# A change to a kernel

A Trainium2 kernel in Tile. Each change is traced through the code before it is run; then its result is given, and at the end why.

## The inputs

From the reference program:

~~~python
kernel_name = 'mk_prb_d2_jaxref_r4_730af6'
~~~

The reference program's inputs, by name, type and shape:

~~~text
L0_attn_x: float32 [1, 4096, 256]
L0_attn_W_q: float32 [256, 256]
L0_attn_W_k: float32 [256, 256]
L0_attn_W_v: float32 [256, 256]
L0_attn_W_g: float32 [256, 256]
L0_attn_W_o: float32 [256, 256]
L0_attn_log_decay: float32 [256]
L0_ffn_expert_sel: float32 [16, 256]
L0_ffn_keys: float32 [16, 256, 128]
L0_ffn_values: float32 [16, 128, 256]
L1_attn_Wg: float32 [4, 256, 256]
L1_attn_bg: float32 [4, 256]
L1_attn_Wv: float32 [4, 256, 256]
L1_attn_bv: float32 [4, 256]
L1_attn_Wd: float32 [4, 256, 256]
L1_attn_bd: float32 [4, 256]
L1_attn_gate_W: float32 [256, 4]
L1_ffn_gate_w: float32 [8, 256]
L1_ffn_gate_b: float32 [8]
L1_ffn_expert_bias: float32 [8]
L1_ffn_w1: float32 [8, 256, 1024]
L1_ffn_b1: float32 [8, 1024]
L1_ffn_w2: float32 [8, 1024, 256]
L1_ffn_b2: float32 [8, 256]
~~~

## The kernel

This version passes the check below.

~~~python
from contextlib import ExitStack
import numpy as np
import concourse.bass as bass
import concourse.tile as tile
from concourse import mybir
from concourse._compat import with_exitstack
from concourse.masks import make_identity, make_upper_triangular
F32 = mybir.dt.float32
I32 = mybir.dt.int32
AF = mybir.ActivationFunctionType
ALU = mybir.AluOpType
AX = mybir.AxisListType
P = 128
T, D = 4096, 256
DC = D // P
CHUNK = 32
TB = 512
NB = T // TB
NT = TB // P
NTT = T // P
E0, H0 = 16, 128
EG = 4
SG = 2
M = 4
E1, FF = 8, 1024
FC = FF // P
SL = 256
SN = SL // P
NS = (T + E1 * (SL - 1)) // SL
NG = M + E1
EPS = 1e-5
@with_exitstack
def tile_two_layers(
    ctx: ExitStack,
    tc: tile.TileContext,
    x: bass.AP,
    w_qkgvo: bass.AP,
    log_decay: bass.AP,
    e_sel: bass.AP,
    e_keys: bass.AP,
    e_vals: bass.AP,
    w_scan: bass.AP,
    b_scan: bass.AP,
    w_gate: bass.AP,
    gate_b: bass.AP,
    expert_bias: bass.AP,
    w1: bass.AP,
    b1: bass.AP,
    w2: bass.AP,
    b2: bass.AP,
    out: bass.AP,
):
    nc = tc.nc
    const = ctx.enter_context(tc.tile_pool(name="const", bufs=1))
    dram = ctx.enter_context(tc.tile_pool(name="dram", bufs=1, space=bass.MemoryType.DRAM))
    res = ctx.enter_context(tc.tile_pool(name="res", bufs=1))
    small = ctx.enter_context(tc.tile_pool(name="small", bufs=3))
    ident = const.tile([P, P], F32, name="ident")
    make_identity(nc, ident)
    before = const.tile([P, P], F32, name="before")
    make_upper_triangular(nc, before, val=1.0, diag=False)
    ones = const.tile([P, P], F32, name="ones")
    nc.gpsimd.memset(ones, 1.0)
    eps = const.tile([P, 1], F32, name="eps")
    nc.gpsimd.memset(eps, EPS)
    xs = [res.tile([P, NT, D], F32, name=f"x_{b}") for b in range(NB)]
    def load_x(b):
        nc.sync.dma_start(out=xs[b], in_=x[b * TB : (b + 1) * TB, :].rearrange("(n p) d -> p n d", p=P))
    load_x(0)
    dec = const.tile([P, 1], F32, name="dec")
    nc.sync.dma_start(out=dec, in_=log_decay[0:1, 0:1].broadcast_to([P, 1]))
    nc.scalar.activation(dec, dec, AF.Sigmoid)
    step = const.tile([P, P], F32, name="step")
    nc.vector.tensor_scalar(step, ones, dec, None, ALU.mult)
    nc.vector.memset(step.rearrange("p (g c) -> p g c", c=CHUNK)[:, :, 0:1], 0.0)
    mask = const.tile([P, P], F32, name="mask")
    nc.vector.tensor_tensor_scan(mask, step, ident, 0.0, ALU.mult, ALU.add)
    xn1T = [res.tile([P, DC, TB], F32, name=f"xn1T_{b}") for b in range(NB)]
    mean1 = res.tile([P, NTT, 2], F32, name="mean1")
    rstd1 = res.tile([P, NTT], F32, name="rstd1")
    logits = res.tile([P, NTT, NG], F32, name="logits")
    sel_d = [dram.tile([E0, TB], F32, name=f"sel_d_{b}") for b in range(NB)]
    comb_d = dram.tile([M, T], F32, name="comb_d")
    xs_d = dram.tile([NS * SL, D], F32, name="xs_d")
    ys_d = dram.tile([NS * SL, D], F32, name="ys_d")
    def layernorm(xt, xn, mv, rstd):
        st = small.tile([P, NT, nc.vector.BN_STATS_DIM], F32, name="st")
        for n in range(NT):
            nc.vector.bn_stats(st[:, n, :], xt[:, n, :])
            nc.vector.bn_aggr(mv[:, n, :], st[:, n, :])
        sd = small.tile([P, NT], F32, name="sd")
        nc.scalar.activation(sd, mv[:, :, 1], AF.Sqrt, bias=eps)
        nc.vector.reciprocal(rstd, sd)
        for n in range(NT):
            nc.vector.tensor_scalar(
                xn[:, n, :], xt[:, n, :], mv[:, n, 0:1], rstd[:, n : n + 1], ALU.subtract, ALU.mult
            )
    def transposed(ps, dst, src):
        for c in range(DC):
            pt = ps.tile([P, TB], F32, name="pt", tag="ps")
            for n in range(NT):
                nc.tensor.transpose(pt[:, n * P : (n + 1) * P], src[:, n, c * P : (c + 1) * P], ident)
            nc.scalar.copy(dst[:, c, :], pt)
    w_scan_sb = const.tile([P, 3, M, DC, D], F32, name="w_scan_sb")
    bs = const.tile([P, 3, M, DC], F32, name="bs")
    with ExitStack() as l0:
        wp = l0.enter_context(tc.tile_pool(name="w0", bufs=1))
        wk = l0.enter_context(tc.tile_pool(name="work0", bufs=1))
        ps = l0.enter_context(tc.tile_pool(name="ps0", bufs=4, space=bass.MemoryType.PSUM))
        pacc = l0.enter_context(tc.tile_pool(name="pacc", bufs=4, space=bass.MemoryType.PSUM))
        es = wp.tile([P, DC, E0], F32, name="es")
        nc.sync.dma_start(out=es, in_=e_sel)
        w5 = []
        for i in range(5):
            w = wp.tile([P, DC, D], F32, name=f"w5_{i}")
            nc.sync.dma_start(out=w, in_=w_qkgvo[i])
            w5.append(w)
        wq, wkk, wg, wv, wo = w5
        load_x(1)
        keys, vals = [], []
        for g in range(E0 // EG):
            k = wp.tile([P, EG, DC, H0], F32, name=f"keys_{g}")
            nc.sync.dma_start(out=k, in_=e_keys[:, g * EG : (g + 1) * EG])
            keys.append(k)
            v = wp.tile([P, EG, D], F32, name=f"vals_{g}")
            nc.sync.dma_start(out=v, in_=e_vals[:, g * EG : (g + 1) * EG])
            vals.append(v)
        gate_w_sb = const.tile([P, DC, NG], F32, name="gate_w_sb")
        nc.sync.dma_start(out=gate_w_sb, in_=w_gate)
        gbias = const.tile([P, 2, E1], F32, name="gbias")
        nc.sync.dma_start(out=gbias[:, 0, :], in_=gate_b.broadcast_to([P, E1]))
        nc.sync.dma_start(out=gbias[:, 1, :], in_=expert_bias.broadcast_to([P, E1]))
        def load_late():
            nc.gpsimd.dma_start(out=w_scan_sb, in_=w_scan)
            nc.gpsimd.dma_start(out=bs, in_=b_scan)
            zero = wk.tile([P, D], F32, name="zero")
            nc.gpsimd.memset(zero, 0.0)
            nc.gpsimd.dma_start(
                out=xs_d.rearrange("(r p) d -> p r d", p=P),
                in_=zero.unsqueeze(1).broadcast_to([P, NS * SN, D]),
            )
        def norm0(b):
            xn = wk.tile([P, NT, D], F32, name=f"xn_{b}", tag="xn", bufs=2)
            mv = small.tile([P, NT, 2], F32, name="mv")
            rstd = small.tile([P, NT], F32, name="rstd")
            layernorm(xs[b], xn, mv, rstd)
            xnT = wk.tile([P, DC, TB], F32, name=f"xnT_{b}", tag="xnT", bufs=2)
            transposed(ps, xnT, xn)
            for n in range(NT):
                nc.gpsimd.tensor_add(xs[b][:, n, :], xs[b][:, n, :], xn[:, n, :])
            psel = ps.tile([P, TB], F32, name=f"psel_{b}", tag="ps")
            for c in range(DC):
                nc.tensor.matmul(psel[:E0, :], es[:, c, :], xnT[:, c, :], start=(c == 0), stop=(c == DC - 1))
            sel = wk.tile([E0, TB], F32, name=f"sel_{b}", tag="sel", bufs=2)
            nc.scalar.activation(sel, psel[:E0, :], AF.Sigmoid)
            nc.sync.dma_start(out=sel_d[b], in_=sel)
            selb = []
            for g in range(E0 // SG):
                sb = wk.tile([P, SG, TB], F32, name=f"selb_{b}_{g}", tag="selb", bufs=4)
                nc.sync.dma_start(out=sb, in_=sel_d[b][g * SG : (g + 1) * SG, :].partition_broadcast(P))
                selb.append(sb)
            return xnT, selb
        def attention0(b, xnT):
            proj = []
            for i, w in enumerate((wq, wkk, wg)):
                t = wk.tile([P, DC, TB], F32, name=f"proj{i}_{b}", tag=f"proj{i}")
                for ec in range(DC):
                    pp = ps.tile([P, TB], F32, name=f"pp{i}_{b}_{ec}", tag="ps")
                    for c in range(DC):
                        nc.tensor.matmul(
                            pp, w[:, c, ec * P : (ec + 1) * P], xnT[:, c, :], start=(c == 0), stop=(c == DC - 1)
                        )
                    if i == 2:
                        nc.scalar.activation(t[:, ec, :], pp, AF.Sigmoid)
                    else:
                        nc.scalar.copy(t[:, ec, :], pp)
                proj.append(t)
            qT, kT, gT = proj
            v = wk.tile([P, NT, D], F32, name=f"v_{b}", tag="v")
            for h in range(NT // 2):
                pv = ps.tile([P, 2, D], F32, name=f"pv_{b}_{h}", tag="ps")
                for k in range(2):
                    n = 2 * h + k
                    for c in range(DC):
                        nc.tensor.matmul(
                            pv[:, k, :], xnT[:, c, n * P : (n + 1) * P], wv[:, c, :],
                            start=(c == 0), stop=(c == DC - 1),
                        )
                nc.scalar.copy(v[:, 2 * h : 2 * h + 2, :], pv)
            pst = ps.tile([P, NT, P], F32, name=f"pst_{b}", tag="ps")
            for n in range(NT):
                for c in range(DC):
                    nc.tensor.matmul(
                        pst[:, n, :], kT[:, c, n * P : (n + 1) * P], qT[:, c, n * P : (n + 1) * P],
                        start=(c == 0), stop=(c == DC - 1),
                    )
            sT = wk.tile([P, NT, P], F32, name=f"sT_{b}", tag="sT")
            nc.vector.tensor_tensor(sT, pst, mask.unsqueeze(1).broadcast_to([P, NT, P]), ALU.mult)
            og = wk.tile([P, DC, TB], F32, name=f"og_{b}", tag="og")
            for ec in range(DC):
                po = ps.tile([P, TB], F32, name=f"po_{b}_{ec}", tag="ps")
                for n in range(NT):
                    nc.tensor.matmul(
                        po[:, n * P : (n + 1) * P], v[:, n, ec * P : (ec + 1) * P], sT[:, n, :], start=True, stop=True
                    )
                nc.vector.tensor_tensor(og[:, ec, :], po, gT[:, ec, :], ALU.mult)
            return og
        def experts0(b, xnT, selb, og):
            acc = [pacc.tile([P, D], F32, name=f"acc_{b}_{n}", tag="acc") for n in range(NT)]
            for n in range(NT):
                for c in range(DC):
                    nc.tensor.matmul(
                        acc[n], og[:, c, n * P : (n + 1) * P], wo[:, c, :], start=(c == 0), stop=False
                    )
            for e in range(E0):
                g, j = divmod(e, EG)
                psc = ps.tile([P, TB], F32, name=f"psc_{b}_{e}", tag="ps")
                for c in range(DC):
                    nc.tensor.matmul(psc, keys[g][:, j, c, :], xnT[:, c, :], start=(c == 0), stop=(c == DC - 1))
                rs = wk.tile([P, TB], F32, name=f"rs_{b}_{e}", tag="rs", bufs=3)
                nc.vector.scalar_tensor_tensor(rs, psc, 0.0, selb[e // SG][:, e % SG, :], ALU.max, ALU.mult)
                for n in range(NT):
                    nc.tensor.matmul(
                        acc[n], rs[:, n * P : (n + 1) * P], vals[g][:, j, :], start=False, stop=(e == E0 - 1)
                    )
            for n in range(NT):
                nc.vector.tensor_add(xs[b][:, n, :], xs[b][:, n, :], acc[n])
        def norm1(b):
            at = slice(b * NT, (b + 1) * NT)
            xn = wk.tile([P, NT, D], F32, name=f"xn1_{b}", tag="xn", bufs=2)
            layernorm(xs[b], xn, mean1[:, at, :], rstd1[:, at])
            transposed(ps, xn1T[b], xn)
            pl = ps.tile([P, NT, NG], F32, name=f"pl_{b}", tag="ps")
            for n in range(NT):
                for c in range(DC):
                    nc.tensor.matmul(
                        pl[:, n, :], xn1T[b][:, c, n * P : (n + 1) * P], gate_w_sb[:, c, :],
                        start=(c == 0), stop=(c == DC - 1),
                    )
            lg = logits[:, at, :]
            nc.vector.tensor_copy(lg, pl)
            for k in range(2):
                nc.vector.tensor_tensor(
                    lg[:, :, M:], lg[:, :, M:], gbias[:, k, :].unsqueeze(1).broadcast_to([P, NT, E1]), ALU.add
                )
        ahead = norm0(0)
        for b in range(NB):
            xnT, selb = ahead
            og = attention0(b, xnT)
            if b + 2 < NB:
                load_x(b + 2)
            if b == 1:
                load_late()
            if b + 1 < NB:
                ahead = norm0(b + 1)
            if b > 0:
                norm1(b - 1)
            experts0(b, xnT, selb, og)
        norm1(NB - 1)
    wk = ctx.enter_context(tc.tile_pool(name="work1", bufs=1))
    ps = ctx.enter_context(tc.tile_pool(name="ps1", bufs=8, space=bass.MemoryType.PSUM))
    def first_max(lg, k, name):
        top = wk.tile([P, NTT], F32, name=f"top_{name}")
        nc.vector.tensor_reduce(top, lg, AX.X, ALU.max)
        oh = wk.tile([P, NTT, k], F32, name=f"oh_{name}")
        nc.vector.tensor_tensor(oh, lg, top.unsqueeze(2).broadcast_to([P, NTT, k]), ALU.is_equal)
        nc.vector.tensor_tensor(oh, oh, rank[:, E1 - k :].unsqueeze(1).broadcast_to([P, NTT, k]), ALU.mult)
        lead = wk.tile([P, NTT], F32, name=f"lead_{name}")
        nc.vector.tensor_reduce(lead, oh, AX.X, ALU.max)
        nc.vector.tensor_tensor(oh, oh, lead.unsqueeze(2).broadcast_to([P, NTT, k]), ALU.is_equal)
        return top, oh
    iota = wk.tile([P, NS], I32, name="iota")
    nc.gpsimd.iota(iota, pattern=[[1, NS]], base=0, channel_multiplier=0)
    count = const.tile([P, NS], F32, name="count")
    nc.vector.tensor_copy(count, iota)
    rank = const.tile([P, E1], F32, name="rank")
    nc.vector.tensor_scalar(rank, count[:, :E1], -1.0, float(E1), ALU.mult, ALU.add)
    v1, oh1 = first_max(logits[:, :, :M], M, "m1")
    rest = wk.tile([P, NTT, M], F32, name="rest")
    nc.vector.scalar_tensor_tensor(rest, oh1, -3.0e38, logits[:, :, :M], ALU.mult, ALU.add)
    v2, oh2 = first_max(rest, M, "m2")
    ex = wk.tile([P, NTT], F32, name="ex")
    nc.vector.tensor_sub(ex, v2, v1)
    nc.scalar.activation(ex, ex, AF.Exp)
    den = wk.tile([P, NTT], F32, name="den")
    nc.vector.tensor_scalar(den, ex, 1.0, None, ALU.add)
    nc.vector.reciprocal(den, den)
    nc.vector.tensor_mul(ex, ex, den)
    comb = wk.tile([P, M, NTT], F32, name="comb")
    comb_v = comb.rearrange("p m n -> p n m")
    nc.vector.tensor_tensor(comb_v, oh1, den.unsqueeze(2).broadcast_to([P, NTT, M]), ALU.mult)
    nc.vector.tensor_tensor(oh2, oh2, ex.unsqueeze(2).broadcast_to([P, NTT, M]), ALU.mult)
    nc.vector.tensor_add(comb_v, comb_v, oh2)
    pct = ps.tile([P, P], F32, name="pct", tag="ps")
    nc.tensor.transpose(pct, comb.rearrange("p m n -> p (m n)"), ident)
    combT = wk.tile([P, P], F32, name="combT")
    nc.vector.tensor_copy(combT, pct)
    nc.sync.dma_start(out=comb_d.rearrange("m (n p) -> (m n) p", p=P), in_=combT)
    _, oh = first_max(logits[:, :, M:], E1, "e")
    ohf = oh.rearrange("p n e -> p (n e)")
    pin = ps.tile([P, NTT, E1], F32, name="pin", tag="ps")
    nc.tensor.matmul(pin.rearrange("p n e -> p (n e)"), before, ohf, start=True, stop=True)
    ptot = ps.tile([P, NTT, E1], F32, name="ptot", tag="ps")
    nc.tensor.matmul(ptot.rearrange("p n e -> p (n e)"), ones, ohf, start=True, stop=True)
    tot = wk.tile([P, E1, NTT], F32, name="tot")
    nc.vector.tensor_copy(tot, ptot.rearrange("p n e -> p e n"))
    keep = wk.tile([P, E1, NTT], F32, name="keep")
    nc.vector.memset(keep, 1.0)
    nc.vector.memset(keep[:, :, 0:1], 0.0)
    upto = wk.tile([P, E1, NTT], F32, name="upto")
    nc.vector.tensor_tensor_scan(
        upto.rearrange("p e n -> p (e n)"), keep.rearrange("p e n -> p (e n)"),
        tot.rearrange("p e n -> p (e n)"), 0.0, ALU.mult, ALU.add,
    )
    NC = T // SL
    above = wk.tile([P, E1, NC], F32, name="above")
    starts = wk.tile([P, NC], F32, name="starts")
    nc.vector.tensor_scalar(starts, count[:, :NC], float(SL), None, ALU.mult)
    nc.vector.tensor_tensor(
        above, upto[:, :, NTT - 1 : NTT].broadcast_to([P, E1, NC]),
        starts.unsqueeze(1).broadcast_to([P, E1, NC]), ALU.is_gt,
    )
    slots = wk.tile([P, E1], F32, name="slots")
    nc.vector.tensor_reduce(slots, above, AX.X, ALU.add)
    ends = wk.tile([P, E1], F32, name="ends")
    nc.vector.tensor_tensor_scan(ends, ones[:, :E1], slots, 0.0, ALU.mult, ALU.add)
    first = wk.tile([P, E1], F32, name="first")
    nc.vector.tensor_sub(first, ends, slots)
    nc.vector.tensor_scalar(first, first, float(SL), None, ALU.mult)
    past = wk.tile([P, NS, E1], F32, name="past")
    nc.vector.tensor_tensor(
        past, ends.unsqueeze(1).broadcast_to([P, NS, E1]), count.unsqueeze(2).broadcast_to([P, NS, E1]), ALU.is_le
    )
    owner = wk.tile([P, NS], F32, name="owner")
    nc.vector.tensor_reduce(owner, past, AX.X, ALU.add)
    nc.vector.tensor_scalar(owner, owner, float(E1 - 1), None, ALU.min)
    owner_i = wk.tile([P, NS], I32, name="owner_i")
    nc.vector.tensor_copy(owner_i, owner)
    nc.vector.tensor_sub(upto, upto, tot)
    nc.vector.tensor_tensor(upto, upto, first.unsqueeze(2).broadcast_to([P, E1, NTT]), ALU.add)
    row = wk.tile([P, NTT, E1], F32, name="row")
    nc.vector.tensor_tensor(row, pin, upto.rearrange("p e n -> p n e"), ALU.add)
    nc.vector.tensor_mul(row, row, oh)
    pos = wk.tile([P, NTT], F32, name="pos")
    nc.vector.tensor_reduce(pos, row, AX.X, ALU.add)
    pos_i = wk.tile([P, NTT], I32, name="pos_i")
    nc.vector.tensor_copy(pos_i, pos)
    for n in range(NTT):
        xn = wk.tile([P, D], F32, name=f"xn2_{n}", tag="xn2", bufs=4)
        nc.gpsimd.tensor_scalar(
            xn, xs[n // NT][:, n % NT, :], mean1[:, n, 0:1], rstd1[:, n : n + 1], ALU.subtract, ALU.mult
        )
        nc.gpsimd.indirect_dma_start(
            out=xs_d, out_offset=bass.IndirectOffsetOnAxis(ap=pos_i[:, n : n + 1], axis=0), in_=xn, in_offset=None
        )
    last = res.tile([P, M, DC], F32, name="last")
    def scans(b):
        acc = wk.tile([P, DC, TB], F32, name=f"acc1_{b}", tag="acc1", bufs=2)
        for m in range(M):
            cb = wk.tile([P, TB], F32, name=f"cb_{b}_{m}", tag="cb", bufs=4)
            nc.sync.dma_start(out=cb, in_=comb_d[m : m + 1, b * TB : (b + 1) * TB].broadcast_to([P, TB]))
            for ec in range(DC):
                pp = []
                for i in range(3):
                    p = ps.tile([P, TB], F32, name=f"p{i}_{b}_{m}_{ec}", tag="ps")
                    for c in range(DC):
                        nc.tensor.matmul(
                            p, w_scan_sb[:, i, m, c, ec * P : (ec + 1) * P], xn1T[b][:, c, :],
                            start=(c == 0), stop=(c == DC - 1),
                        )
                    pp.append(p)
                acts = []
                for i, f in enumerate((AF.Sigmoid, AF.Tanh, AF.Sigmoid)):
                    t = wk.tile([P, TB], F32, name=f"act{i}_{b}_{m}_{ec}", tag=f"act{i}", bufs=2)
                    nc.scalar.activation(t, pp[i], f, bias=bs[:, i, m, ec : ec + 1])
                    acts.append(t)
                g, v, a = acts
                nc.vector.tensor_mul(v, g, v)
                nc.vector.tensor_scalar(a, a, 0.998, 0.001, ALU.mult, ALU.add)
                h = wk.tile([P, TB], F32, name=f"h_{b}_{m}_{ec}", tag="h", bufs=2)
                state = last[:, m, ec : ec + 1]
                nc.vector.tensor_tensor_scan(h, a, v, 0.0 if b == 0 else state, ALU.mult, ALU.add)
                if b + 1 < NB:
                    nc.scalar.copy(state, h[:, TB - 1 : TB])
                if m == 0:
                    nc.vector.tensor_mul(acc[:, ec, :], h, cb)
                else:
                    nc.vector.tensor_mul(h, h, cb)
                    nc.vector.tensor_add(acc[:, ec, :], acc[:, ec, :], h)
        for k in range(NT // 2):
            pt = ps.tile([P, 2, D], F32, name=f"pt1_{b}_{k}", tag="ps")
            for i in range(2):
                for ec in range(DC):
                    n = 2 * k + i
                    nc.tensor.transpose(
                        pt[:, i, ec * P : (ec + 1) * P], acc[:, ec, n * P : (n + 1) * P], ident
                    )
            nc.vector.tensor_add(xs[b][:, 2 * k : 2 * k + 2, :], xs[b][:, 2 * k : 2 * k + 2, :], pt)
    def expert(j):
        e = nc.sync.value_load(owner_i[0:1, j : j + 1], min_val=0, max_val=E1 - 1)
        w1s = wk.tile([P, DC, FF], F32, name=f"w1s_{j}", tag="w1s", bufs=2)
        nc.sync.dma_start(out=w1s, in_=w1[bass.ds(e, 1)].rearrange("o p c f -> p (o c) f"))
        w2s = wk.tile([P, FC, D], F32, name=f"w2s_{j}", tag="w2s", bufs=2)
        nc.sync.dma_start(out=w2s, in_=w2[bass.ds(e, 1)].rearrange("o p c d -> p (o c) d"))
        b1s = wk.tile([P, FC], F32, name=f"b1s_{j}", tag="b1s", bufs=2)
        nc.sync.dma_start(out=b1s, in_=b1[bass.ds(e, 1)].rearrange("o p c -> p (o c)"))
        b2s = wk.tile([P, D], F32, name=f"b2s_{j}", tag="b2s", bufs=2)
        nc.sync.dma_start(out=b2s, in_=b2[bass.ds(e, 1), :].broadcast_to([P, D]))
        xr = wk.tile([P, SN, D], F32, name=f"xr_{j}", tag="xr", bufs=2)
        nc.sync.dma_start(out=xr, in_=xs_d[j * SL : (j + 1) * SL, :].rearrange("(n p) d -> p n d", p=P))
        px = ps.tile([P, DC, SL], F32, name=f"px_{j}", tag="ps")
        for c in range(DC):
            for n in range(SN):
                nc.tensor.transpose(px[:, c, n * P : (n + 1) * P], xr[:, n, c * P : (c + 1) * P], ident)
        xT = wk.tile([P, DC, SL], F32, name=f"xT_{j}", tag="xT", bufs=2)
        nc.vector.tensor_copy(xT, px)
        hT = wk.tile([P, FC, SL], F32, name=f"hT_{j}", tag="hT", bufs=2)
        for f in range(FC):
            ph = ps.tile([P, SL], F32, name=f"ph_{j}_{f}", tag="ps")
            for c in range(DC):
                nc.tensor.matmul(
                    ph, w1s[:, c, f * P : (f + 1) * P], xT[:, c, :], start=(c == 0), stop=(c == DC - 1)
                )
            if f % 2 == 0:
                nc.scalar.activation(hT[:, f, :], ph, AF.Relu, bias=b1s[:, f : f + 1])
            else:
                nc.vector.tensor_scalar(hT[:, f, :], ph, b1s[:, f : f + 1], 0.0, ALU.add, ALU.max)
        y = wk.tile([P, SN, D], F32, name=f"y_{j}", tag="y", bufs=2)
        for n in range(SN):
            py = ps.tile([P, D], F32, name=f"py_{j}_{n}", tag="ps")
            for f in range(FC):
                nc.tensor.matmul(
                    py, hT[:, f, n * P : (n + 1) * P], w2s[:, f, :], start=(f == 0), stop=(f == FC - 1)
                )
            nc.vector.tensor_add(y[:, n, :], py, b2s)
        nc.scalar.dma_start(out=ys_d[j * SL : (j + 1) * SL, :].rearrange("(n p) d -> p n d", p=P), in_=y)
    def finish(b):
        for n in range(NT):
            yr = wk.tile([P, D], F32, name=f"yr_{b}_{n}", tag="xn2", bufs=4)
            k = b * NT + n
            nc.gpsimd.indirect_dma_start(
                out=yr, out_offset=None, in_=ys_d, in_offset=bass.IndirectOffsetOnAxis(ap=pos_i[:, k : k + 1], axis=0)
            )
            nc.vector.tensor_add(xs[b][:, n, :], xs[b][:, n, :], yr)
        nc.sync.dma_start(out=out[b * TB : (b + 1) * TB, :].rearrange("(n p) d -> p n d", p=P), in_=xs[b])
    for b in range(NB // 2):
        scans(b)
    for j in range(NS):
        expert(j)
    for b in range(NB // 2):
        finish(b)
    for b in range(NB // 2, NB):
        scans(b)
        finish(b)
def _laid_out(inputs):
    a = {k: np.asarray(v) for k, v in inputs.items()}
    def rows(w):
        w = w.reshape(*w.shape[:-2], -1, P, w.shape[-1])
        return np.swapaxes(w, -3, -2)
    qkgvo = [a[f"L0_attn_W_{k}"].T for k in "qkgvo"]
    scan = np.stack([a[f"L1_attn_W{k}"] for k in "gvd"])
    bias = np.stack([a[f"L1_attn_b{k}"] for k in "gvd"])
    return {
        "x": a["L0_attn_x"].reshape(T, D),
        "w_qkgvo": rows(np.stack(qkgvo)),
        "log_decay": a["L0_attn_log_decay"].reshape(1, D),
        "e_sel": rows(a["L0_ffn_expert_sel"].T),
        "e_keys": np.moveaxis(rows(a["L0_ffn_keys"]), 1, 0),
        "e_vals": np.moveaxis(a["L0_ffn_values"], 1, 0),
        "w_scan": np.moveaxis(rows(scan), 2, 0),
        "b_scan": np.moveaxis(bias.reshape(3, M, DC, P), 3, 0),
        "w_gate": rows(np.concatenate([a["L1_attn_gate_W"], a["L1_ffn_gate_w"].T], axis=1)),
        "gate_b": a["L1_ffn_gate_b"].reshape(1, E1),
        "expert_bias": a["L1_ffn_expert_bias"].reshape(1, E1),
        "w1": rows(a["L1_ffn_w1"]),
        "b1": np.swapaxes(a["L1_ffn_b1"].reshape(E1, FC, P), 1, 2),
        "w2": rows(a["L1_ffn_w2"]),
        "b2": a["L1_ffn_b2"],
    }
def kernel(**inputs):
    import concourse.bacc as bacc
    from concourse.bass_utils import run_bass_kernel_spmd
    nc = bacc.Bacc("TRN2", target_bir_lowering=False, num_devices=1)
    arrays, args = {}, []
    for name, a in _laid_out(inputs).items():
        a = np.ascontiguousarray(a)
        arrays[f"in_{name}_dram"] = a
        args.append(
            nc.dram_tensor(f"in_{name}_dram", a.shape, mybir.dt.from_np(a.dtype), kind="ExternalInput").ap()
        )
    args.append(nc.dram_tensor("out_dram", (T, D), F32, kind="ExternalOutput").ap())
    with tile.TileContext(nc) as tc:
        tile_two_layers(tc, *args)
    r = run_bass_kernel_spmd(nc, [arrays], core_ids=[0])
    return r.results[0]["out_dram"].reshape(1, T, D)
~~~

## The check

Each version is built for the chip and then run in the instruction-level simulator with its race detector on. The run must end, and the outputs must be finite and agree with the reference within bounds. A version can fail by a data race, a semaphore race, a deadlock, NaN or inf, wrong values, a read of memory that it has not written, or a refusal by the build. The simulator fills memory that was never written with NaN and refuses most reads of bytes that still belong to an earlier tile. Tile gives a tile its slot at its first write; tiles of one tag take their slots in the order in which the code first writes them, while other ready work may be reordered; a deadlock over slots is found when the kernel is built.

## Change 1, to the kernel above

~~~diff
--- before.py
+++ after.py
@@ -29,6 +29,8 @@
 NS = (T + E1 * (SL - 1)) // SL
 NG = M + E1
 EPS = 1e-5
+LAG = 3
+PE = mybir.EngineType.PE
 @with_exitstack
 def tile_two_layers(
     ctx: ExitStack,
@@ -75,12 +77,18 @@
     nc.vector.memset(step.rearrange("p (g c) -> p g c", c=CHUNK)[:, :, 0:1], 0.0)
     mask = const.tile([P, P], F32, name="mask")
     nc.vector.tensor_tensor_scan(mask, step, ident, 0.0, ALU.mult, ALU.add)
-    xn1T = [res.tile([P, DC, TB], F32, name=f"xn1T_{b}") for b in range(NB)]
     mean1 = res.tile([P, NTT, 2], F32, name="mean1")
     rstd1 = res.tile([P, NTT], F32, name="rstd1")
     logits = res.tile([P, NTT, NG], F32, name="logits")
+    last = res.tile([P, M, DC], F32, name="last")
+    iota = const.tile([P, NS], I32, name="iota")
+    nc.gpsimd.iota(iota, pattern=[[1, NS]], base=0, channel_multiplier=0)
+    count = const.tile([P, NS], F32, name="count")
+    nc.vector.tensor_copy(count, iota)
+    rank = const.tile([P, E1], F32, name="rank")
+    nc.vector.tensor_scalar(rank, count[:, :E1], -1.0, float(E1), ALU.mult, ALU.add)
     sel_d = [dram.tile([E0, TB], F32, name=f"sel_d_{b}") for b in range(NB)]
-    comb_d = dram.tile([M, T], F32, name="comb_d")
+    comb_d = [dram.tile([M, TB], F32, name=f"comb_d_{b}") for b in range(NB)]
     xs_d = dram.tile([NS * SL, D], F32, name="xs_d")
     ys_d = dram.tile([NS * SL, D], F32, name="ys_d")
     def layernorm(xt, xn, mv, rstd):
@@ -101,21 +109,91 @@
             for n in range(NT):
                 nc.tensor.transpose(pt[:, n * P : (n + 1) * P], src[:, n, c * P : (c + 1) * P], ident)
             nc.scalar.copy(dst[:, c, :], pt)
+            yield
+    def first_max(wk, lg, nt, k, name):
+        top = wk.tile([P, nt], F32, name=f"top_{name}")
+        nc.vector.tensor_reduce(top, lg, AX.X, ALU.max)
+        oh = wk.tile([P, nt, k], F32, name=f"oh_{name}")
+        nc.vector.tensor_tensor(oh, lg, top.unsqueeze(2).broadcast_to([P, nt, k]), ALU.is_equal)
+        nc.vector.tensor_tensor(oh, oh, rank[:, E1 - k :].unsqueeze(1).broadcast_to([P, nt, k]), ALU.mult)
+        lead = wk.tile([P, nt], F32, name=f"lead_{name}")
+        nc.vector.tensor_reduce(lead, oh, AX.X, ALU.max)
+        nc.vector.tensor_tensor(oh, oh, lead.unsqueeze(2).broadcast_to([P, nt, k]), ALU.is_equal)
+        return top, oh
     w_scan_sb = const.tile([P, 3, M, DC, D], F32, name="w_scan_sb")
     bs = const.tile([P, 3, M, DC], F32, name="bs")
+    sk = ctx.enter_context(tc.tile_pool(name="scan", bufs=1))
+    psc1 = ctx.enter_context(tc.tile_pool(name="ps_scan", bufs=3, space=bass.MemoryType.PSUM))
+    xn1T = {}
+    def scans(b):
+        acc = sk.tile([P, DC, TB], F32, name=f"acc1_{b}", tag="acc1", bufs=1)
+        for m in range(M):
+            cb = sk.tile([P, TB], F32, name=f"cb_{b}_{m}", tag="cb", bufs=3)
+            nc.sync.dma_start(out=cb, in_=comb_d[b][m : m + 1, :].broadcast_to([P, TB]))
+            for ec in range(DC):
+                pp = []
+                for i in range(3):
+                    p = psc1.tile([P, TB], F32, name=f"p{i}_{b}_{m}_{ec}", tag="sc")
+                    for c in range(DC):
+                        nc.tensor.matmul(
+                            p, w_scan_sb[:, i, m, c, ec * P : (ec + 1) * P], xn1T[b][:, c, :],
+                            start=(c == 0), stop=(c == DC - 1),
+                        )
+                    pp.append(p)
+                acts = []
+                for i, f in enumerate((AF.Sigmoid, AF.Tanh, AF.Sigmoid)):
+                    t = sk.tile([P, TB], F32, name=f"act{i}_{b}_{m}_{ec}", tag=f"act{i}", bufs=2)
+                    nc.scalar.activation(t, pp[i], f, bias=bs[:, i, m, ec : ec + 1])
+                    acts.append(t)
+                g, v, a = acts
+                nc.vector.tensor_mul(v, g, v)
+                nc.vector.tensor_scalar(a, a, 0.998, 0.001, ALU.mult, ALU.add)
+                h = sk.tile([P, TB], F32, name=f"h_{b}_{m}_{ec}", tag="h", bufs=2)
+                state = last[:, m, ec : ec + 1]
+                nc.vector.tensor_tensor_scan(h, a, v, 0.0 if b == 0 else state, ALU.mult, ALU.add)
+                if b + 1 < NB:
+                    nc.scalar.copy(state, h[:, TB - 1 : TB])
+                if m == 0:
+                    nc.vector.tensor_mul(acc[:, ec, :], h, cb)
+                else:
+                    nc.vector.tensor_mul(h, h, cb)
+                    nc.vector.tensor_add(acc[:, ec, :], acc[:, ec, :], h)
+                yield
+        for k in range(NT // 2):
+            pt = psc1.tile([P, 2, D], F32, name=f"pt1_{b}_{k}", tag="sc")
+            for i in range(2):
+                for ec in range(DC):
+                    n = 2 * k + i
+                    nc.tensor.transpose(
+                        pt[:, i, ec * P : (ec + 1) * P], acc[:, ec, n * P : (n + 1) * P], ident
+                    )
+            nc.vector.tensor_add(xs[b][:, 2 * k : 2 * k + 2, :], xs[b][:, 2 * k : 2 * k + 2, :], pt)
+        yield
+    def all_scans():
+        for b in range(NB):
+            yield from scans(b)
+    UNITS = M * DC + 1
+    scan_steps = all_scans()
+    steps_done = 0
+    def scan_step(k=1):
+        nonlocal steps_done
+        for _ in range(k):
+            next(scan_steps)
+            steps_done += 1
     with ExitStack() as l0:
         wp = l0.enter_context(tc.tile_pool(name="w0", bufs=1))
         wk = l0.enter_context(tc.tile_pool(name="work0", bufs=1))
-        ps = l0.enter_context(tc.tile_pool(name="ps0", bufs=4, space=bass.MemoryType.PSUM))
-        pacc = l0.enter_context(tc.tile_pool(name="pacc", bufs=4, space=bass.MemoryType.PSUM))
+        ps = l0.enter_context(tc.tile_pool(name="ps0", bufs=3, space=bass.MemoryType.PSUM))
+        pacc = l0.enter_context(tc.tile_pool(name="pacc", bufs=2, space=bass.MemoryType.PSUM))
+        l0.enter_context(tc.manual_schedule(engines={PE}))
         es = wp.tile([P, DC, E0], F32, name="es")
         nc.sync.dma_start(out=es, in_=e_sel)
-        w5 = []
-        for i in range(5):
-            w = wp.tile([P, DC, D], F32, name=f"w5_{i}")
+        def load_w(i, pool, **kw):
+            w = pool.tile([P, DC, D], F32, name=f"w5_{i}", **kw)
             nc.sync.dma_start(out=w, in_=w_qkgvo[i])
-            w5.append(w)
-        wq, wkk, wg, wv, wo = w5
+            return w
+        wq, wkk = load_w(0, wk, tag="xn", bufs=2), load_w(1, wk, tag="xn", bufs=2)
+        wg, wv, wo = (load_w(i, wp) for i in (2, 3, 4))
         load_x(1)
         keys, vals = [], []
         for g in range(E0 // EG):
@@ -139,30 +217,48 @@
                 out=xs_d.rearrange("(r p) d -> p r d", p=P),
                 in_=zero.unsqueeze(1).broadcast_to([P, NS * SN, D]),
             )
-        def norm0(b):
+        wqk = wp.tile([P, DC, D], F32, name="wqk")
+        def fold():
+            raw = []
+            for j, w in enumerate((wq, wkk)):
+                r = wk.tile([P, DC, D], F32, name=f"raw_{j}", tag=("v", "og")[j])
+                pt = ps.tile([P, DC, D], F32, name=f"ptw_{j}", tag="ps")
+                for ec in range(DC):
+                    for c in range(DC):
+                        nc.tensor.transpose(
+                            pt[:, ec, c * P : (c + 1) * P], w[:, c, ec * P : (ec + 1) * P], ident
+                        )
+                nc.vector.tensor_copy(r, pt)
+                raw.append(r)
+            pw = ps.tile([P, DC, D], F32, name="pw", tag="ps")
+            for c in range(DC):
+                for ec in range(DC):
+                    nc.tensor.matmul(
+                        pw[:, c, :], raw[0][:, ec, c * P : (c + 1) * P], raw[1][:, ec, :],
+                        start=(ec == 0), stop=(ec == DC - 1),
+                    )
+            nc.vector.tensor_copy(wqk, pw)
+        def norm0(b, out):
             xn = wk.tile([P, NT, D], F32, name=f"xn_{b}", tag="xn", bufs=2)
             mv = small.tile([P, NT, 2], F32, name="mv")
             rstd = small.tile([P, NT], F32, name="rstd")
             layernorm(xs[b], xn, mv, rstd)
+            yield
             xnT = wk.tile([P, DC, TB], F32, name=f"xnT_{b}", tag="xnT", bufs=2)
-            transposed(ps, xnT, xn)
+            yield from transposed(ps, xnT, xn)
             for n in range(NT):
                 nc.gpsimd.tensor_add(xs[b][:, n, :], xs[b][:, n, :], xn[:, n, :])
             psel = ps.tile([P, TB], F32, name=f"psel_{b}", tag="ps")
             for c in range(DC):
                 nc.tensor.matmul(psel[:E0, :], es[:, c, :], xnT[:, c, :], start=(c == 0), stop=(c == DC - 1))
-            sel = wk.tile([E0, TB], F32, name=f"sel_{b}", tag="sel", bufs=2)
+            sel = wk.tile([E0, TB], F32, name=f"sel_{b}", tag="sel", bufs=1)
             nc.scalar.activation(sel, psel[:E0, :], AF.Sigmoid)
             nc.sync.dma_start(out=sel_d[b], in_=sel)
-            selb = []
-            for g in range(E0 // SG):
-                sb = wk.tile([P, SG, TB], F32, name=f"selb_{b}_{g}", tag="selb", bufs=4)
-                nc.sync.dma_start(out=sb, in_=sel_d[b][g * SG : (g + 1) * SG, :].partition_broadcast(P))
-                selb.append(sb)
-            return xnT, selb
+            out[b] = xnT
+            yield
         def attention0(b, xnT):
             proj = []
-            for i, w in enumerate((wq, wkk, wg)):
+            for i, w in enumerate((wqk, wg)):
                 t = wk.tile([P, DC, TB], F32, name=f"proj{i}_{b}", tag=f"proj{i}")
                 for ec in range(DC):
                     pp = ps.tile([P, TB], F32, name=f"pp{i}_{b}_{ec}", tag="ps")
@@ -170,12 +266,21 @@
                         nc.tensor.matmul(
                             pp, w[:, c, ec * P : (ec + 1) * P], xnT[:, c, :], start=(c == 0), stop=(c == DC - 1)
                         )
-                    if i == 2:
+                    if i == 1:
                         nc.scalar.activation(t[:, ec, :], pp, AF.Sigmoid)
                     else:
                         nc.scalar.copy(t[:, ec, :], pp)
                 proj.append(t)
-            qT, kT, gT = proj
+            yT, gT = proj
+            pst = ps.tile([P, NT, P], F32, name=f"pst_{b}", tag="ps")
+            for n in range(NT):
+                for c in range(DC):
+                    nc.tensor.matmul(
+                        pst[:, n, :], xnT[:, c, n * P : (n + 1) * P], yT[:, c, n * P : (n + 1) * P],
+                        start=(c == 0), stop=(c == DC - 1),
+                    )
+            sT = wk.tile([P, NT, P], F32, name=f"sT_{b}", tag="sT")
+            nc.vector.tensor_tensor(sT, pst, mask.unsqueeze(1).broadcast_to([P, NT, P]), ALU.mult)
             v = wk.tile([P, NT, D], F32, name=f"v_{b}", tag="v")
             for h in range(NT // 2):
                 pv = ps.tile([P, 2, D], F32, name=f"pv_{b}_{h}", tag="ps")
@@ -187,15 +292,7 @@
                             start=(c == 0), stop=(c == DC - 1),
                         )
                 nc.scalar.copy(v[:, 2 * h : 2 * h + 2, :], pv)
-            pst = ps.tile([P, NT, P], F32, name=f"pst_{b}", tag="ps")
-            for n in range(NT):
-                for c in range(DC):
-                    nc.tensor.matmul(
-                        pst[:, n, :], kT[:, c, n * P : (n + 1) * P], qT[:, c, n * P : (n + 1) * P],
-                        start=(c == 0), stop=(c == DC - 1),
-                    )
-            sT = wk.tile([P, NT, P], F32, name=f"sT_{b}", tag="sT")
-            nc.vector.tensor_tensor(sT, pst, mask.unsqueeze(1).broadcast_to([P, NT, P]), ALU.mult)
+            yield
             og = wk.tile([P, DC, TB], F32, name=f"og_{b}", tag="og")
             for ec in range(DC):
                 po = ps.tile([P, TB], F32, name=f"po_{b}_{ec}", tag="ps")
@@ -204,32 +301,48 @@
                         po[:, n * P : (n + 1) * P], v[:, n, ec * P : (ec + 1) * P], sT[:, n, :], start=True, stop=True
                     )
                 nc.vector.tensor_tensor(og[:, ec, :], po, gT[:, ec, :], ALU.mult)
-            return og
-        def experts0(b, xnT, selb, og):
-            acc = [pacc.tile([P, D], F32, name=f"acc_{b}_{n}", tag="acc") for n in range(NT)]
-            for n in range(NT):
-                for c in range(DC):
-                    nc.tensor.matmul(
-                        acc[n], og[:, c, n * P : (n + 1) * P], wo[:, c, :], start=(c == 0), stop=False
-                    )
-            for e in range(E0):
+            yield og
+        def experts0(b, xnT, og, beside):
+            acc = [pacc.tile([P, 2, D], F32, name=f"acc_{b}_{h}", tag="acc") for h in range(NT // 2)]
+            selb, rs = {}, {}
+            def scores(e):
                 g, j = divmod(e, EG)
+                if e % SG == 0:
+                    sb = wk.tile([P, SG, TB], F32, name=f"selb_{b}_{e}", tag="selb", bufs=3)
+                    nc.sync.dma_start(out=sb, in_=sel_d[b][e : e + SG, :].partition_broadcast(P))
+                    selb[e // SG] = sb
                 psc = ps.tile([P, TB], F32, name=f"psc_{b}_{e}", tag="ps")
                 for c in range(DC):
                     nc.tensor.matmul(psc, keys[g][:, j, c, :], xnT[:, c, :], start=(c == 0), stop=(c == DC - 1))
-                rs = wk.tile([P, TB], F32, name=f"rs_{b}_{e}", tag="rs", bufs=3)
-                nc.vector.scalar_tensor_tensor(rs, psc, 0.0, selb[e // SG][:, e % SG, :], ALU.max, ALU.mult)
+                rs[e] = wk.tile([P, TB], F32, name=f"rs_{b}_{e}", tag="rs", bufs=3)
+                nc.vector.scalar_tensor_tensor(rs[e], psc, 0.0, selb[e // SG][:, e % SG, :], ALU.max, ALU.mult)
+            def into(n, lhsT, rhs, first, stop):
+                nc.tensor.matmul(
+                    acc[n // 2][:, n % 2, :], lhsT, rhs, start=first and n % 2 == 0, stop=stop, skip_group_check=True
+                )
+            scores(0)
+            for n in range(NT):
+                for c in range(DC):
+                    into(n, og[:, c, n * P : (n + 1) * P], wo[:, c, :], c == 0, False)
+            scores(1)
+            for e in range(E0):
+                if e + 2 < E0:
+                    scores(e + 2)
+                g, j = divmod(e, EG)
                 for n in range(NT):
-                    nc.tensor.matmul(
-                        acc[n], rs[:, n * P : (n + 1) * P], vals[g][:, j, :], start=False, stop=(e == E0 - 1)
-                    )
-            for n in range(NT):
-                nc.vector.tensor_add(xs[b][:, n, :], xs[b][:, n, :], acc[n])
+                    into(n, rs[e][:, n * P : (n + 1) * P], vals[g][:, j, :], False, e == E0 - 1)
+                for step in beside.get(e, ()):
+                    step()
+            for h in range(NT // 2):
+                at = xs[b][:, 2 * h : 2 * h + 2, :]
+                nc.vector.tensor_add(at, at, acc[h])
         def norm1(b):
             at = slice(b * NT, (b + 1) * NT)
             xn = wk.tile([P, NT, D], F32, name=f"xn1_{b}", tag="xn", bufs=2)
             layernorm(xs[b], xn, mean1[:, at, :], rstd1[:, at])
-            transposed(ps, xn1T[b], xn)
+            yield
+            xn1T[b] = res.tile([P, DC, TB], F32, name=f"xn1T_{b}", tag="xn1T", bufs=LAG + 2)
+            yield from transposed(ps, xn1T[b], xn)
             pl = ps.tile([P, NT, NG], F32, name=f"pl_{b}", tag="ps")
             for n in range(NT):
                 for c in range(DC):
@@ -243,60 +356,68 @@
                 nc.vector.tensor_tensor(
                     lg[:, :, M:], lg[:, :, M:], gbias[:, k, :].unsqueeze(1).broadcast_to([P, NT, E1]), ALU.add
                 )
-        ahead = norm0(0)
+            v1, oh1 = first_max(small, lg[:, :, :M], NT, M, "m1")
+            rest = small.tile([P, NT, M], F32, name="rest")
+            nc.vector.scalar_tensor_tensor(rest, oh1, -3.0e38, lg[:, :, :M], ALU.mult, ALU.add)
+            v2, oh2 = first_max(small, rest, NT, M, "m2")
+            ex = small.tile([P, NT], F32, name="ex")
+            nc.vector.tensor_sub(ex, v2, v1)
+            nc.scalar.activation(ex, ex, AF.Exp)
+            den = small.tile([P, NT], F32, name="den")
+            nc.vector.tensor_scalar(den, ex, 1.0, None, ALU.add)
+            nc.vector.reciprocal(den, den)
+            nc.vector.tensor_mul(ex, ex, den)
+            comb = small.tile([P, M, NT], F32, name="comb")
+            comb_v = comb.rearrange("p m n -> p n m")
+            nc.vector.tensor_tensor(comb_v, oh1, den.unsqueeze(2).broadcast_to([P, NT, M]), ALU.mult)
+            nc.vector.tensor_tensor(oh2, oh2, ex.unsqueeze(2).broadcast_to([P, NT, M]), ALU.mult)
+            nc.vector.tensor_add(comb_v, comb_v, oh2)
+            yield
+            pct = ps.tile([P, P], F32, name=f"pct_{b}", tag="ps")
+            nc.tensor.transpose(pct[: M * NT, :], comb.rearrange("p m n -> p (m n)"), ident)
+            combT = small.tile([M * NT, P], F32, name="combT")
+            nc.vector.tensor_copy(combT, pct[: M * NT, :])
+            nc.sync.dma_start(out=comb_d[b].rearrange("m (n p) -> (m n) p", p=P), in_=combT)
+            yield
+        def rest_of(it):
+            for _ in it:
+                pass
+        xnT = {}
+        rest_of(norm0(0, xnT))
+        fold()
         for b in range(NB):
-            xnT, selb = ahead
-            og = attention0(b, xnT)
+            att = attention0(b, xnT[b])
+            next(att)
+            if b + 1 < NB:
+                ahead = norm0(b + 1, xnT)
+                next(ahead)
+            if b > 0:
+                back = norm1(b - 1)
+                next(back)
+            og = next(att)
             if b + 2 < NB:
                 load_x(b + 2)
             if b == 1:
                 load_late()
+            beside = {e: [] for e in range(E0)}
+            if b > 0:
+                for e in (0, 1, 2, 6):
+                    beside[e].append(lambda: next(back))
             if b + 1 < NB:
-                ahead = norm0(b + 1)
-            if b > 0:
-                norm1(b - 1)
-            experts0(b, xnT, selb, og)
-        norm1(NB - 1)
+                for e in (3, 4, 5):
+                    beside[e].append(lambda: next(ahead))
+            if b >= LAG:
+                for e in range(1, E0, 2):
+                    beside[e].append(scan_step)
+                beside[E0 - 1].append(scan_step)
+            experts0(b, xnT[b], og, beside)
+        back = norm1(NB - 1)
+        next(back)
+        scan_step(2)
+        rest_of(back)
     wk = ctx.enter_context(tc.tile_pool(name="work1", bufs=1))
-    ps = ctx.enter_context(tc.tile_pool(name="ps1", bufs=8, space=bass.MemoryType.PSUM))
-    def first_max(lg, k, name):
-        top = wk.tile([P, NTT], F32, name=f"top_{name}")
-        nc.vector.tensor_reduce(top, lg, AX.X, ALU.max)
-        oh = wk.tile([P, NTT, k], F32, name=f"oh_{name}")
-        nc.vector.tensor_tensor(oh, lg, top.unsqueeze(2).broadcast_to([P, NTT, k]), ALU.is_equal)
-        nc.vector.tensor_tensor(oh, oh, rank[:, E1 - k :].unsqueeze(1).broadcast_to([P, NTT, k]), ALU.mult)
-        lead = wk.tile([P, NTT], F32, name=f"lead_{name}")
-        nc.vector.tensor_reduce(lead, oh, AX.X, ALU.max)
-        nc.vector.tensor_tensor(oh, oh, lead.unsqueeze(2).broadcast_to([P, NTT, k]), ALU.is_equal)
-        return top, oh
-    iota = wk.tile([P, NS], I32, name="iota")
-    nc.gpsimd.iota(iota, pattern=[[1, NS]], base=0, channel_multiplier=0)
-    count = const.tile([P, NS], F32, name="count")
-    nc.vector.tensor_copy(count, iota)
-    rank = const.tile([P, E1], F32, name="rank")
-    nc.vector.tensor_scalar(rank, count[:, :E1], -1.0, float(E1), ALU.mult, ALU.add)
-    v1, oh1 = first_max(logits[:, :, :M], M, "m1")
-    rest = wk.tile([P, NTT, M], F32, name="rest")
-    nc.vector.scalar_tensor_tensor(rest, oh1, -3.0e38, logits[:, :, :M], ALU.mult, ALU.add)
-    v2, oh2 = first_max(rest, M, "m2")
-    ex = wk.tile([P, NTT], F32, name="ex")
-    nc.vector.tensor_sub(ex, v2, v1)
-    nc.scalar.activation(ex, ex, AF.Exp)
-    den = wk.tile([P, NTT], F32, name="den")
-    nc.vector.tensor_scalar(den, ex, 1.0, None, ALU.add)
-    nc.vector.reciprocal(den, den)
-    nc.vector.tensor_mul(ex, ex, den)
-    comb = wk.tile([P, M, NTT], F32, name="comb")
-    comb_v = comb.rearrange("p m n -> p n m")
-    nc.vector.tensor_tensor(comb_v, oh1, den.unsqueeze(2).broadcast_to([P, NTT, M]), ALU.mult)
-    nc.vector.tensor_tensor(oh2, oh2, ex.unsqueeze(2).broadcast_to([P, NTT, M]), ALU.mult)
-    nc.vector.tensor_add(comb_v, comb_v, oh2)
-    pct = ps.tile([P, P], F32, name="pct", tag="ps")
-    nc.tensor.transpose(pct, comb.rearrange("p m n -> p (m n)"), ident)
-    combT = wk.tile([P, P], F32, name="combT")
-    nc.vector.tensor_copy(combT, pct)
-    nc.sync.dma_start(out=comb_d.rearrange("m (n p) -> (m n) p", p=P), in_=combT)
-    _, oh = first_max(logits[:, :, M:], E1, "e")
+    ps = ctx.enter_context(tc.tile_pool(name="ps1", bufs=5, space=bass.MemoryType.PSUM))
+    _, oh = first_max(wk, logits[:, :, M:], NTT, E1, "e")
     ohf = oh.rearrange("p n e -> p (n e)")
     pin = ps.tile([P, NTT, E1], F32, name="pin", tag="ps")
     nc.tensor.matmul(pin.rearrange("p n e -> p (n e)"), before, ohf, start=True, stop=True)
@@ -353,49 +474,6 @@
         nc.gpsimd.indirect_dma_start(
             out=xs_d, out_offset=bass.IndirectOffsetOnAxis(ap=pos_i[:, n : n + 1], axis=0), in_=xn, in_offset=None
         )
-    last = res.tile([P, M, DC], F32, name="last")
-    def scans(b):
-        acc = wk.tile([P, DC, TB], F32, name=f"acc1_{b}", tag="acc1", bufs=2)
-        for m in range(M):
-            cb = wk.tile([P, TB], F32, name=f"cb_{b}_{m}", tag="cb", bufs=4)
-            nc.sync.dma_start(out=cb, in_=comb_d[m : m + 1, b * TB : (b + 1) * TB].broadcast_to([P, TB]))
-            for ec in range(DC):
-                pp = []
-                for i in range(3):
-                    p = ps.tile([P, TB], F32, name=f"p{i}_{b}_{m}_{ec}", tag="ps")
-                    for c in range(DC):
-                        nc.tensor.matmul(
-                            p, w_scan_sb[:, i, m, c, ec * P : (ec + 1) * P], xn1T[b][:, c, :],
-                            start=(c == 0), stop=(c == DC - 1),
-                        )
-                    pp.append(p)
-                acts = []
-                for i, f in enumerate((AF.Sigmoid, AF.Tanh, AF.Sigmoid)):
-                    t = wk.tile([P, TB], F32, name=f"act{i}_{b}_{m}_{ec}", tag=f"act{i}", bufs=2)
-                    nc.scalar.activation(t, pp[i], f, bias=bs[:, i, m, ec : ec + 1])
-                    acts.append(t)
-                g, v, a = acts
-                nc.vector.tensor_mul(v, g, v)
-                nc.vector.tensor_scalar(a, a, 0.998, 0.001, ALU.mult, ALU.add)
-                h = wk.tile([P, TB], F32, name=f"h_{b}_{m}_{ec}", tag="h", bufs=2)
-                state = last[:, m, ec : ec + 1]
-                nc.vector.tensor_tensor_scan(h, a, v, 0.0 if b == 0 else state, ALU.mult, ALU.add)
-                if b + 1 < NB:
-                    nc.scalar.copy(state, h[:, TB - 1 : TB])
-                if m == 0:
-                    nc.vector.tensor_mul(acc[:, ec, :], h, cb)
-                else:
-                    nc.vector.tensor_mul(h, h, cb)
-                    nc.vector.tensor_add(acc[:, ec, :], acc[:, ec, :], h)
-        for k in range(NT // 2):
-            pt = ps.tile([P, 2, D], F32, name=f"pt1_{b}_{k}", tag="ps")
-            for i in range(2):
-                for ec in range(DC):
-                    n = 2 * k + i
-                    nc.tensor.transpose(
-                        pt[:, i, ec * P : (ec + 1) * P], acc[:, ec, n * P : (n + 1) * P], ident
-                    )
-            nc.vector.tensor_add(xs[b][:, 2 * k : 2 * k + 2, :], xs[b][:, 2 * k : 2 * k + 2, :], pt)
     def expert(j):
         e = nc.sync.value_load(owner_i[0:1, j : j + 1], min_val=0, max_val=E1 - 1)
         w1s = wk.tile([P, DC, FF], F32, name=f"w1s_{j}", tag="w1s", bufs=2)
@@ -443,15 +521,13 @@
             )
             nc.vector.tensor_add(xs[b][:, n, :], xs[b][:, n, :], yr)
         nc.sync.dma_start(out=out[b * TB : (b + 1) * TB, :].rearrange("(n p) d -> p n d", p=P), in_=xs[b])
-    for b in range(NB // 2):
-        scans(b)
+    scan_step((NB - 1) * UNITS - steps_done)
     for j in range(NS):
         expert(j)
-    for b in range(NB // 2):
+    for b in range(NB - 1):
         finish(b)
-    for b in range(NB // 2, NB):
-        scans(b)
-        finish(b)
+    scan_step(UNITS)
+    finish(NB - 1)
 def _laid_out(inputs):
     a = {k: np.asarray(v) for k, v in inputs.items()}
     def rows(w):
~~~

### Trace

**Step 1. The hunks, in order.**
- Constants: `LAG = 3`, `PE`.
- Setup: `xn1T` leaves `res`. `last`, `iota`, `count` and `rank` move up. `comb_d` becomes eight DRAM tiles `[M, TB]`.
- `transposed` becomes a generator. `first_max` takes a pool and a length. `scans` moves up, with pool `scan` and PSUM pool `ps_scan` (3, tag `sc`). `scan_step` drives it.
- Layer 0 pools: `ps0` 4 to 3, `pacc` 4 to 2, plus `manual_schedule(engines={PE})`.
- Weights: `wq` and `wkk` load into `wk` under tag `xn`, `bufs=2`. `wg`, `wv`, `wo` stay in `wp`.
- New `fold` builds `wqk`, using tags `v`, `og` in SBUF and `ps` in PSUM.
- `norm0` is a generator. `sel` has one slot, and the `selb` loads move into `experts0`.
- `attention0` uses `wqk` and `wg`, and computes scores from `xnT` and `yT`.
- `experts0` packs two accumulators per bank, scores run two ahead, and `beside` callbacks run inside it.
- `norm1` writes `xn1T[b]` in `LAG + 2` slots and does the gating per block.
- The main loop interleaves all this. The tail pool `ps1` has 5 banks, and the old gating block and old `scans` go.
- The end of the kernel runs the remaining scan steps, the experts and the finishes.

**Step 2. Moved names.** `rank` is written from `count`, and `count` from `iota`, in setup, before `norm1` calls `first_max`. `last` is written by `nc.scalar.copy(state, ...)` in block 0 and first read in block 1, since b == 0 takes 0.0. `before` and `ones` are untouched. Each has a writer under its name.

**Step 3. PSUM banks.** In layer 0: `ps_scan` 3 + `ps0` 3 + `pacc` 2 = 8. After the stack closes: 3 + 5 = 8. `acc` is `[P, 2, 256]` fp32, 2 KiB, one bank. The count fits.

**Step 4. Two groups in one accumulator bank: does a start clear a partner's sum?** `start=first and n % 2 == 0` gives: n=0 c=0 starts; n=0 c=1 adds; n=1 c=0 has no start. By the Trainium skill's PSUM page, the start clears the bits of the whole bank over the written quadrants, so n=1 finds clear bits in columns 256..511 and overwrites; its c=1 then adds. n=2 starts the other bank. The expert matmuls never start. The sums hold provided these run in this order on TensorE, which completes matmuls in program order.

**Step 5. The folded product.** `wq[:, c, e]` holds rows d. `raw[0][:, ec, d]` holds rows e. `pw[:, c, :]` sums over e the product Wq[d,e]·Wk[d',e]. Then `yT[d', i]` = Σ_d A[d,d'] x_i[d], and `pst[j,i]` = x_j·y_i = k_j·q_i, as before. In `pw`, the c=0 group is complete before c=1 starts, so the cleared bits cost nothing.

**Step 6. Tag `xn`: who holds the two slots when `xn_0` is first written?** In code order the first writes under this tag are:
1. `wq`, by `load_w(0, wk, tag="xn", bufs=2)`;
2. `wkk`, by `load_w(1, wk, tag="xn", bufs=2)`;
3. `xn_0`, by `layernorm` inside `rest_of(norm0(0, xnT))`.

Two slots, so the third tile needs one back from `wq` or `wkk`. Their only readers are the transposes in `fold`: `nc.tensor.transpose(pt[:, ec, ...], w[:, c, ...], ident)`. The main code reads:

`rest_of(norm0(0, xnT))`
`fold()`

So the readers that would release a slot stand after `norm0(0)` in the code.

**Step 7. Can `fold`'s transposes run ahead of `norm0(0)`?** Two constraints bear on this. First, the TensorE stream is put under `manual_schedule(engines={PE})`; its body is not printed, so nothing rests on it alone. Second, the PSUM tag. `norm0(0)` first-writes, in pool `ps0`, tag `ps`: `pt` for c=0, `pt` for c=1, `psel_0`. `fold` then first-writes `ptw_0`, `ptw_1` and `pw` under that same pool and tag. Tiles of one tag are first written in code order, so `ptw_0` cannot be written before `pt` for c=0.

The chain closes on itself:
- the first write of `ptw_0` follows the first write of `pt`;
- that write is a transpose of `xn_0`, so it needs `xn_0`;
- `xn_0` needs a slot of `xn`, so it needs `wq` or `wkk` released;
- `wq` is released only after the transposes into `ptw_0`, and `wkk` only after those into `ptw_1`, whose first write follows that of `ptw_0`.

The three free banks of `ps0` do not help, because the order and not the count blocks it. Nor does any other engine read `wq` in place of TensorE. This is a cycle over slots, present on the first trip and on every schedule.

**Step 8. Generator counts.** `norm1` yields once after the norm, twice in `transposed`, once after gating, once at the end: 5. The loop calls `next(back)` once and then at e = 0, 1, 2, 6: 5. `norm0` yields 1 + 2 + 1 = 4, against one call plus e = 3, 4, 5. `back` and `ahead` are late-bound, but called within the same b. `attention0` yields twice. No `StopIteration` arises.

**Step 9. Scan steps.** `UNITS` = 9. For b = 3..7, odd e gives 8 and e = 15 one more: 9 per trip, 45 in all. `scan_step(2)` makes 47. The tail runs 63 − 47 = 16, then 9, totalling 72. At b=3 blocks 0..2 of `xn1T` exist; at b=7 `xn1T_6` takes the slot of `xn1T_1`, whose scan ended at b=4. `w_scan_sb` is loaded at b == 1. These counts agree.

**Step 10. Does the scatter loop still read the right `xs`?** The unchanged loop computes `xs[n // NT][:, n % NT, :]` minus `mean1`, times `rstd1`. Before, it stood ahead of every `scans` call. Now scans 0..4 have run in code order by then, and each ends with `nc.vector.tensor_add(xs[b][...], xs[b][...], pt)`. The read of blocks 0..4 therefore sees layer-1 attention already added while the statistics are those from before it. Dependencies keep code order, so the expert inputs for 2560 tokens would be wrong. This is a second fault, at run time.

**Step 11. Weighing.** The cycle of step 7 stops the build, on every schedule, before any value exists. The wrong expert inputs of step 10 would show only in a version that ran. The forecast is a deadlock over the slots of tag `xn`, found when the kernel is built.

Verdict before the run: it deadlocks (chance of passing: 2 in 100).

### Result

The version deadlocked.

~~~text
DeadlockException: Deadlock detected!
Tile xn_0_182 (needed by I-197, InstTensorScalarPtr from kernel.py::103) is waiting for a slot of tag 'xn' of pool 'work0' (bufs=2); all of that tag's slots are held by w5_0_149, w5_1_151.
If the tiles on a line above must be live at the same time, raise bufs= for their tag or give some of them another tag.
  line 568, in kernel: with tile.TileContext(nc) as tc:
~~~

## Trying a fix

Steps 6 and 7: I-197, the layernorm write of xn_0_182, waits on both slots (bufs=2), held by w5_0_149 and w5_1_151 until fold. Folding must come first. Step 10's second fault is mended too: the scatter needs rows saved before scans change xs.

~~~diff
--- before.py
+++ after.py
@@ -92,4 +92,5 @@
     xs_d = dram.tile([NS * SL, D], F32, name="xs_d")
     ys_d = dram.tile([NS * SL, D], F32, name="ys_d")
+    xn_d = [dram.tile([TB, D], F32, name=f"xn_d_{b}") for b in range(NB)]
     def layernorm(xt, xn, mv, rstd):
         st = small.tile([P, NT, nc.vector.BN_STATS_DIM], F32, name="st")
@@ -341,4 +342,5 @@
             xn = wk.tile([P, NT, D], F32, name=f"xn1_{b}", tag="xn", bufs=2)
             layernorm(xs[b], xn, mean1[:, at, :], rstd1[:, at])
+            nc.sync.dma_start(out=xn_d[b].rearrange("(n p) d -> p n d", p=P), in_=xn)
             yield
             xn1T[b] = res.tile([P, DC, TB], F32, name=f"xn1T_{b}", tag="xn1T", bufs=LAG + 2)
@@ -384,6 +386,6 @@
                 pass
         xnT = {}
+        fold()
         rest_of(norm0(0, xnT))
-        fold()
         for b in range(NB):
             att = attention0(b, xnT[b])
@@ -469,7 +471,5 @@
     for n in range(NTT):
         xn = wk.tile([P, D], F32, name=f"xn2_{n}", tag="xn2", bufs=4)
-        nc.gpsimd.tensor_scalar(
-            xn, xs[n // NT][:, n % NT, :], mean1[:, n, 0:1], rstd1[:, n : n + 1], ALU.subtract, ALU.mult
-        )
+        nc.sync.dma_start(out=xn, in_=xn_d[n // NT][(n % NT) * P : (n % NT + 1) * P, :])
         nc.gpsimd.indirect_dma_start(
             out=xs_d, out_offset=bass.IndirectOffsetOnAxis(ap=pos_i[:, n : n + 1], axis=0), in_=xn, in_offset=None
~~~

With fold first, its transposes need only the two weights and ident, so both xn slots come free before xn_0. Saved rows are the layer-1 norm that the scatter used before, in DRAM, with no added SBUF. Layer 0 totals about 210,400 of about 212,800 usable bytes per partition by count, which is tight. The manual TensorE order shows no further cycle, though its body is unprinted; that and the space are the remaining risks. Chance of passing: 85 in 100.

The patched version passed the check.

The run confirms that the patched version builds and passes in the simulator; it was not run on a chip. The swap cures the cycle, giving up `norm0(0)` ahead of `fold()`. "Folding must come first" is too strong: another tag for `wq` and `wkk`, first reused after `fold()`, would also break the cycle. The scatter hunks restore rows from before the scans, for eight stores and 32 loads through DRAM; no run tested them alone.

## Why change 1 failed

The rule that decides the case is the stated Tile behaviour: tiles of one tag are first written in code order, and a tile gets its slot at that first write. A slot must therefore come back through readers that need nothing from the tile that waits.

Before the change, `wq` and `wkk` had tiles of their own in `wp`, so no later tile of their tag waited for them, and `fold` did not exist. The message prints the wait of `xn_0` and the two holders. That the transposes in `fold` cannot run first is read from the code, by the order of the tag `ps`.

On a chip. The build stops while the instructions are being ordered, so no program exists and nothing reaches a chip.

The trace in hindsight. Steps 6 and 7 decided it. Step 7 set the unprinted body of `manual_schedule` aside and needed none of it.

Recounted: banks 8 and 8; `norm1` 5 yields, `norm0` 4; scan steps 45, 47, 63, 72; 5 blocks of 512 are 2560 tokens. All agree.

Step 1 is false in "`xn1T` leaves `res`": `norm1` still takes it from that pool, by `res.tile(..., tag="xn1T", bufs=LAG + 2)`; only the list in setup goes. Nothing later rests on this.

Step 10 follows from the code: the scatter would read `xs` after the adds of the scans. The failing version never ran, and the patched version changes these lines together with the swap. Whether the check's bounds would have refused the altered inputs, as step 11 takes for granted, is thus not shown.

To carry over. When a tile is moved into a shared tag to save space, list that tag's first writes in code order. Then check, for each first write that finds all `bufs` slots taken, that the remaining uses of at least one holder can be issued before it, including through the order of the PSUM tag that those uses write.
